# A change to a kernel

A Trainium2 kernel in raw Bass. Each change is traced through the code before it is run; then its result is given, and at the end why.

## The inputs

From the reference program:

~~~python
kernel_name = 'mk_seq_preln_d2_jaxref_r8_cf7c97'
~~~

The reference program's inputs, by name, type and shape:

~~~text
L0_attn_hidden_states: float32 [1, 1024, 512]
L0_attn_in_proj_w: float32 [10304, 512]
L0_attn_conv_weight: float32 [6144, 4]
L0_attn_conv_bias: float32 [6144]
L0_attn_dt_bias: float32 [64]
L0_attn_A_log: float32 [64]
L0_attn_D: float32 [64]
L0_attn_norm_weight: float32 [4096]
L0_attn_out_proj_w: float32 [512, 4096]
L0_ffn_gate_qweight: int32 [64, 1376]
L0_ffn_gate_scales: float32 [4, 1376]
L0_ffn_gate_qzeros: int32 [4, 172]
L0_ffn_gate_g_idx: int32 [512]
L0_ffn_up_qweight: int32 [64, 1376]
L0_ffn_up_scales: float32 [4, 1376]
L0_ffn_up_qzeros: int32 [4, 172]
L0_ffn_up_g_idx: int32 [512]
L0_ffn_down_qweight: int32 [172, 512]
L0_ffn_down_scales: float32 [10, 512]
L0_ffn_down_qzeros: int32 [10, 64]
L0_ffn_down_g_idx: int32 [1376]
L1_attn_Wq: float32 [512, 16, 32]
L1_attn_bq: float32 [16, 32]
L1_attn_Wk: float32 [512, 16, 8]
L1_attn_bk: float32 [16, 8]
L1_attn_Wv: float32 [512, 16, 8]
L1_attn_bv: float32 [16, 8]
L1_ffn_W_base: float32 [512, 512]
L1_ffn_b_base: float32 [512]
L1_ffn_W_router: float32 [8, 512]
L1_ffn_A: float32 [8, 16, 512]
L1_ffn_B: float32 [8, 512, 16]
~~~

## The kernel

This version passes the check below. Parts that the changes do not touch are left out, as marked.

~~~python
from contextlib import ExitStack
import numpy as np
import concourse.bass as bass
from concourse import mybir
F32 = mybir.dt.float32
F32R = mybir.dt.float32r
BF16 = mybir.dt.bfloat16
I32 = mybir.dt.int32
U32 = mybir.dt.uint32
ALU = mybir.AluOpType
ACT = mybir.ActivationFunctionType
AX = mybir.AxisListType
P = 128
L = 1024
D = 512
KT = D // P
# ... lines 17 to 19 left out
H = 64
HD = 64
# ... lines 22 to 26 left out
TILES = GW // P + 2
TB, TC = TILES - 2, TILES - 1
WT = TILES + KT + GW // P
RAW = 4
EPS = 1e-5
LOG_FLOOR = -87.0
PART = 3
NTHR = 63
KD = PART + PART * HG + NTHR
MASK = -32768.0
INTER = 1376
GRP = 128
NT = -(-INTER // P)
GU = D // GRP
GD = INTER // GRP
NI = NT * P
NSC = 2 * GU * NI // P
NSD = GD * D // P
NGI = 2 * D // P
NGD = NI // P
def wait(eng, sem, count):
    if isinstance(count, int) and count <= 0:
        return
# ... lines 50 to 59 stand in the diff
        last = pe.matmul(out, lhs(k)[1], rhs(k)[0], start=False, stop=(k == k_tiles - 1))
    return last
def mixer(nc, io, ctx, x_res, ident, mean_var2, rstd2, q_prep):
    def sb(name, shape, dt=F32):
        return ctx.enter_context(nc.sbuf_tensor(name, shape, dt))
    def pb(name):
        return ctx.enter_context(nc.psum_tensor(name, [P, 512], F32))
    def sem(name):
        return ctx.enter_context(nc.semaphore(name))
    xn_hi = sb("xn_hi", [P, KT, L], F32R)
    xn_lo = sb("xn_lo", [P, KT, L], F32R)
    w_raw = sb("w_raw", [P, RAW, 512])
    w_hi = sb("w_hi", [P, WT, 512], F32R)
    w_lo = sb("w_lo", [P, WT, 512], F32R)
    conv_w = sb("conv_taps", [P, G, TILES, TAPS + 1])
    norm_w = sb("norm_scale", [P, G, GW // P])
    halo = sb("halo", [P, TILES, TAPS - 1])
    conv = sb("conv", [P, 2, HALF])
    q_buf = sb("q_buf", [P, 6, GRP])
    q_index_i = sb("qi_words", [P, NGI + NGD + 1], I32)
    q_index_f = sb("qi_f", [P, NGI + NGD])
    xbc = sb("xbc", [P, TILES, L])
# ... lines 82 to 114 left out
    p_tile, p_gate, p_d0, p_d1 = pb("p_tile"), pb("p_gate"), pb("p_d0"), pb("p_d1")
    p_x, p_in, p_y, p_gb = pb("p_x"), pb("p_in"), pb("p_y"), pb("p_gb")
# ... lines 117 to 119 left out
    s_x = [sem(f"s_x{i}") for i in range(NC)]
    s_ident, s_const = sem("s_ident"), sem("s_const")
    s_raw = [sem(f"s_raw{i}") for i in range(RAW)]
    s_dl = [sem("s_dl0"), sem("s_dl1")]
    s_parts = sem("s_parts")
    s_dconst = sem("s_dconst")
    ln_st, ln_var, ln_rs, ln_xn, ln_tr, ln_hi, ln_lo = (sem(f"ln_{k}") for k in "abcdefg")
    dt_mm, dt_ve, dt_ac, dt_tp = (sem(f"dt_{k}") for k in ("mm", "ve", "ac", "tp"))
    s_split_dt = sem("s_split_dt")
    s_q_in, s_q_ve, s_q_out = sem("s_q_in"), sem("s_q_ve"), sem("s_q_out")
    l2_st, l2_var, l2_rs = (sem(f"l2_{k}") for k in ("st", "var", "rs"))
    s_xt, s_gb, s_d, s_prj, s_gate, s_zt, s_out, s_inter, s_intra, s_stn = (
        sem(f"pe_{k}") for k in ("xt", "gb", "d", "prj", "gate", "zt", "out", "inter", "intra", "stn"))
    s_xs, s_e, s_cin, s_xc, s_sg, s_zhi, s_ss, s_whi = (
        sem(f"act_{k}") for k in ("xs", "e", "cin", "xc", "sg", "zhi", "ss", "whi"))
    s_head = sem("ve_head")
    s_gm, s_m, s_tap, s_zlo, s_res, s_t, s_y, s_z, s_stu, s_v, s_wloo = (
        sem(f"ve_{k}") for k in ("gm", "m", "tap", "zlo", "res", "t", "y", "z", "stu", "v", "wloo"))
    s_xdt, s_xw, s_xd, s_std, s_txd, s_rs, s_wlo = (
        sem(f"pool_{k}") for k in ("xdt", "xw", "xd", "std", "txd", "rs", "wlo"))
# ... lines 140 to 163 left out
    def heads(k, c):
        return head_g[:, k, c, :].unsqueeze(2).broadcast_to([P, HG, HD])
# ... lines 166 to 187 left out
    def _(sp):
        for c in range(NC):
            sp.dma_start(x_res[:, c, :], io["x"][c * P:(c + 1) * P, :]).then_inc(s_x[c], 16)
            if c == 0:
                sp.dma_start(ident[:], io["ident"]).then_inc(s_ident, 16)
# ... lines 193 to 198 left out
        sp.dma_start(d_b[:], io["d"].broadcast_to([P, H])).then_inc(s_const, 16)
# ... lines 200 to 262 left out
    def _(pool):
        def group(g, last):
            for c in range(NC):
                n = g * NC + c
                st = g * (NC - 1) + c
                if c > 0:
                    pool.wait_ge(s_stu, n)
                    pool.tensor_tensor(by_head(state_dec[:]), by_head(state[:]), heads(ETOT, c), ALU.mult)\
# ... lines 271 to 275 left out
                pool.tensor_tensor(by_head(x_w[:]), by_head(xs[:, c % 2, :]), heads(DTW, c), ALU.mult)\
                    .then_inc(s_xw, 1)
                wait(pool, s_intra, n)
                pool.tensor_tensor(by_head(x_dt[:]), by_head(xs[:, c % 2, :]), heads(DT, c), ALU.mult)\
# ... lines 280 to 283 left out
                pool.tensor_tensor(by_head(x_d[:]), by_head(xs[:, c % 2, :]),
                                   d_g[:].unsqueeze(2).broadcast_to([P, HG, HD]), ALU.mult)\
# ... lines 286 to 290 left out
                if c > 0:
                    pool.wait_ge(s_t, st)
                    pool.wait_ge(s_xd, n + 1)
                    pool.tensor_tensor(y[:, c % 2, :], y[:, c % 2, :], x_d[:], ALU.add).then_inc(s_txd, 1)
# ... lines 295 to 323 left out
    def _(act):
        def w_round(g, w):
            n = g * WT + w
            act.wait_ge(s_raw[w % RAW], 16 * (g * len(range(w % RAW, WT, RAW)) + w // RAW + 1))
            if w < TILES + KT:
                act.activation(w_hi[:, w, :], w_raw[:, w % RAW, :], ACT.Copy).then_inc(s_whi, 1)
# ... lines 330 to 342 left out
        def z_round(m):
            act.wait_ge(s_zt, m + 1)
            act.activation(zt_hi[:].rearrange("p k t -> p (k t)"), p_in[:], ACT.Copy).then_inc(s_zhi, 1)
# ... lines 346 to 349 left out
        def group(g, last):
            for c in range(NC):
# ... lines 352 to 359 left out
                act.activation(xs[:, c % 2, :], p_x[:], ACT.Copy).then_inc(s_xs, 1)
# ... lines 361 to 390 left out
        for c in range(NC):
            act.wait_ge(ln_tr, c + 1)
            act.activation(xn_hi[:, :, c * P:(c + 1) * P], (p_x, p_in)[c % 2][:].rearrange("p (k t) -> p k t", k=KT),
                           ACT.Copy).then_inc(ln_hi, 1)
# ... lines 395 to 427 left out
    def _(ve):
        def tile_taps(T, g, j, hf, steps, bank=None):
# ... lines 430 to 432 left out
            for k in steps:
# ... lines 434 to 436 left out
                if k < TAPS - 1:
                    tap = TAPS - 2 - k
                    sh = TAPS - 1 - tap
                    ve.scalar_tensor_tensor(out=conv[:, s, sh:], in0=p[:, 0:HALF - sh],
                                            scalar=conv_w[:, bass.ds(g, 1), j, tap],
                                            in1=conv[:, s, sh:], op0=ALU.mult, op1=ALU.add).then_inc(s_tap, 1)
                elif hf == 0:
                    ve.tensor_copy(halo[:, j, :], p[:, HALF - TAPS + 1:]).then_inc(s_tap, 1)
                else:
                    tap = k - TAPS + 1
                    sh = TAPS - 1 - tap
                    ve.scalar_tensor_tensor(out=conv[:, s, 0:sh], in0=halo[:, j, tap:],
                                            scalar=conv_w[:, bass.ds(g, 1), j, tap],
                                            in1=conv[:, s, 0:sh], op0=ALU.mult, op1=ALU.add).then_inc(s_tap, 1)
# ... lines 451 to 455 left out
        def z_rest(m):
            ve.wait_ge(s_zhi, m + 1)
            ve.tensor_tensor(zt_lo[:].rearrange("p k t -> p (k t)"), p_in[:],
                             zt_hi[:].rearrange("p k t -> p (k t)").bitcast(F32), ALU.subtract).then_inc(s_zlo, 1)
        def residual(m, c):
# ... lines 461 to 463 left out
            ve.scalar_tensor_tensor(out=x_res[:, c, :], in0=p_y[:], scalar=g_rstd[:, c % 2:c % 2 + 1],
                                    in1=x_res[:, c, :], op0=ALU.mult, op1=ALU.add).then_inc(s_res, 1)
        def w_rest(g, w):
            ve.wait_ge(s_whi, g * WT + w + 1)
            raw, hi, lo = w_raw[:, w % RAW, :], w_hi[:, w, :].bitcast(F32), w_lo[:, w, :]
            if w < TILES + KT:
                ve.tensor_tensor(lo, raw, hi, ALU.subtract).then_inc(s_wloo, 1)
            else:
                ve.scalar_tensor_tensor(out=lo, in0=raw, scalar=norm_w[:, bass.ds(g, 1), w - TILES - KT],
                                        in1=hi, op0=ALU.mult, op1=ALU.subtract).then_inc(s_wloo, 1)
# ... lines 474 to 478 left out
        def variance_of(chunks):
            ve.wait_ge(l2_var, NC - 1 if chunks.stop < NC else NC + 1)
            ve.tensor_scalar(rstd2[:, chunks], mean_var2[:, chunks, 1], EPS, None, ALU.add).then_inc(l2_var, 1)
        def small_operands():
# ... lines 483 to 491 left out
            ve.tensor_tensor(q_rest, q_raw, q_parts[0], ALU.subtract).then_inc(s_q_ve, 1)
            ve.tensor_scalar(q_zero1, q_zero4, 1.0, None, ALU.add).then_inc(s_q_ve, 1)
            ve.tensor_tensor(q_index_f[:], q_index_f[:], q_index, ALU.add).then_inc(s_q_ve, 1)
# ... lines 495 to 500 left out
            ve.tensor_tensor(q_rest, q_rest, q_parts[1], ALU.subtract).then_inc(s_q_ve, 1)
            ve.wait_ge(s_q_ve, 11)
            ve.tensor_copy(q_parts[2], q_rest).then_inc(s_q_ve, 1)
        def group(g, last):
# ... lines 505 to 509 left out
            ve.tensor_scalar(d_g[:], d_b[:, bass.ds(g * HG, HG)], 1.0, None, ALU.mult).then_inc(s_head, 1)
            for c in range(NC):
# ... lines 512 to 519 left out
                ve.tensor_tensor(gm, p_gb[:, 0:P], tri[:], ALU.mult).then_inc(s_gm, 1)
# ... lines 521 to 553 left out
                if c > 0:
                    ve.wait_ge(s_std, st)
                    ve.tensor_tensor(state[:], p_x[:], state_dec[:], ALU.add).then_inc(s_stu, 1)
# ... lines 557 to 564 left out
                if c > 0:
                    ve.wait_ge(s_txd, st)
                    ve.tensor_tensor(y[:, c % 2, :], y[:, c % 2, :], p_y[:], ALU.add).then_inc(s_y, 1)
                else:
# ... lines 569 to 571 left out
                    ve.tensor_tensor(y[:, c % 2, :], x_d[:], p_y[:], ALU.add).then_inc(s_y, 1)
# ... lines 573 to 575 left out
                ve.tensor_tensor(z[:], y[:, c % 2, :], gate[:], ALU.mult).then_inc(s_z, 1)
# ... lines 577 to 581 left out
        def ln_rest(c):
            ve.wait_ge(ln_hi, c + 1)
            ve.tensor_tensor(xn_lo[:, :, c * P:(c + 1) * P], (p_x, p_in)[c % 2][:].rearrange("p (k t) -> p k t", k=KT),
                             xn_hi[:, :, c * P:(c + 1) * P].bitcast(F32), ALU.subtract).then_inc(ln_lo, 1)
        for c in range(NC + 3):
# ... lines 587 to 599 left out
            if c < NC:
                ve.wait_ge(ln_var, 2 * c + 1)
                ve.tensor_scalar(rstd[:, c:c + 1], mean_var[:, c, 1:2], EPS, None, ALU.add).then_inc(ln_var, 1)
# ... lines 603 to 611 left out
        for a in range(2):
            rows = slice(a * H, (a + 1) * H)
# ... lines 614 to 617 left out
        ve.tensor_scalar(t_w, t_e, 1.0, None, ALU.add).then_inc(dt_ve, 1)
        ve.wait_ge(dt_ve, 5)
        ve.tensor_scalar(t_dt, t_w, -1.0, None, ALU.add).then_inc(dt_ve, 1)
        ve.tensor_scalar(t_v, t_v, 0.0, None, ALU.max).then_inc(dt_ve, 1)
        ve.wait_ge(dt_ve, 7)
        ve.tensor_tensor(t_dt, t_e, t_dt, ALU.subtract).then_inc(dt_ve, 1)
        ve.wait_ge(dt_ve, 8)
        ve.wait_ge(dt_ac, 5)
        ve.tensor_tensor(t_dt, t_dt, t_rem, ALU.mult).then_inc(s_split_dt, 1)
        ve.wait_ge(s_split_dt, 3)
        ve.tensor_tensor(t_dt, t_dt, t_r, ALU.add).then_inc(dt_ve, 1)
        ve.tensor_scalar(head_c[:, 2:3], head_c[:, 3:4], -1.0, None, ALU.mult).then_inc(dt_ve, 1)
        ve.wait_ge(dt_ve, 10)
        ve.tensor_tensor(t_dt, t_dt, t_v, ALU.add).then_inc(ln_st, 1)
        ve.wait_ge(ln_st, NC + 1)
        ve.tensor_scalar(t_a, t_dt, head_c[:, 2:3], LOG_FLOOR, ALU.mult, ALU.max).then_inc(ln_st, 1)
        ve.wait_ge(ln_st, NC + 2)
        ve.wait_ge(s_split_dt, 2)
        ve.tensor_tensor_scan(t_cum, t_mask, t_a, 0.0, ALU.mult, ALU.add).then_inc(ln_st, 1)
        ve.wait_ge(ln_st, NC + 3)
        cum_c = t_cum.rearrange("p (c t) -> p c t", t=P)
        ve.tensor_tensor(t_rem.rearrange("p (c t) -> p c t", t=P), cum_c[:, :, P - 1:P].broadcast_to([P, CH, P]),
                         cum_c, ALU.subtract).then_inc(dt_ve, 1)
        ve.tensor_copy(t_parts[0], t_cum).then_inc(dt_ve, 1)
        ve.wait_ge(dt_ve, 12)
        ve.tensor_tensor(t_r, t_cum, t_parts[0], ALU.subtract).then_inc(ln_st, 1)
# ... lines 644 to 646 left out
        ve.tensor_tensor(t_parts[2], t_r, t_parts[1], ALU.subtract).then_inc(dt_ve, 1)
# ... lines 648 to 656 left out
        ve.tensor_tensor(dtw_t[:], dtw_t[:], dt_t[:], ALU.mult).then_inc(dt_ve, 1)
# ... lines 658 to 670 left out
    def _(pe):
        def conv_tile(T, g, j, hf, bank=None):
# ... lines 673 to 683 left out
        def z_transpose(m):
            pe.wait_ge(s_z, m + 1)
            for k in range(GW // P):
                mm = pe.transpose(p_in[:, k * P:(k + 1) * P], z[:, k * P:(k + 1) * P], ident[:])
            mm.then_inc(s_zt, 1)
# ... lines 689 to 706 left out
        def group(g, last):
            for c in range(NC):
# ... lines 709 to 715 left out
                for j in range(GW // P):
                    mm = pe.transpose(p_x[:, j * P:(j + 1) * P], xbc[:, j, cs], ident[:])
                mm.then_inc(s_xt, 1)
# ... lines 719 to 731 left out
                for k, p in enumerate((p_d0, p_d1)):
                    mm = pe.matmul(p[:], d_lhs[:, c % 2, :], d_rhs[:, c % 2, k * 512:(k + 1) * 512],
                                   start=True, stop=True)
                mm.then_inc(s_d, 1)
# ... lines 736 to 759 left out
                for h in range(HG):
                    mm = pe.matmul(p_y[:, h * HD:(h + 1) * HD], em[:, c % 2, h * P:(h + 1) * P],
                                   x_dt[:, h * HD:(h + 1) * HD], start=True, stop=True)
                mm.then_inc(s_intra, 1)
# ... lines 764 to 766 left out
        for c in range(NC):
            pe.wait_ge(ln_xn, c + 1)
            wait(pe, ln_lo, c - 1)
            for k in range(KT):
                mm = pe.transpose((p_x, p_in)[c % 2][:, k * P:(k + 1) * P], xnt[:, c % 2, k * P:(k + 1) * P], ident[:])
            mm.then_inc(ln_tr, 1)
# ... lines 773 to 782 left out
        for src, dst in ((t_dt, p_gate), (t_cum, p_y), (t_rem, p_gb), (None, p_d0)):
            for b in range(CH):
                rows_c = src[:, b * P:(b + 1) * P] if src is not None \
                    else t_cum[:, (b + 1) * P - 1:(b + 1) * P].broadcast_to([P, P])
                mm = pe.transpose(dst[:, b * P:(b + 1) * P], rows_c, ident[:])
            mm.then_inc(dt_tp, 1)
# ... lines 789 to 801 left out
def swiglu_up(nc, io, ctx, x_res, h_hi, h_ring, h_rows, h_put, wd_hi, wd_lo, ident, mean_var, rstd, q_prep, early):
    def sb(name, shape, dt=F32):
        return ctx.enter_context(nc.sbuf_tensor(name, shape, dt))
    def pb(name):
        return ctx.enter_context(nc.psum_tensor(name, [P, 512], F32))
    def sem(name):
        return ctx.enter_context(nc.semaphore(name))
# ... lines 809 to 815 left out
    h_lo = sb("h_rest", [P, 2, HALF], F32R)
    rows = h_lo.bitcast(F32)
# ... lines 818 to 830 left out
    f_zero = sem("f_zero")
    f_gu, f_d, f_shift, f_scales, f_scales_d, f_hot = (
        sem(f"f_{k}") for k in ("gu", "d", "shift", "scales", "scales_d", "hot"))
    ln_xn, ln_tr, ln_hi, ln_lo = (sem(f"fln_{k}") for k in "abcd")
    s_q = [sem(f"f_q{m}") for m in range(3)]
    s_dq, s_g, s_u = (sem(f"f_pe_{k}") for k in ("dq", "g", "u"))
    s_unp, s_wz, s_wf, s_h = (sem(f"f_ve_{k}") for k in ("unp", "wz", "wf", "h"))
    s_hi, s_ga, s_hh, s_lo, s_lod = sem("f_act_hi"), sem("f_act_ga"), sem("f_act_hh"), sem("f_pool_lo"), sem("f_ve_lod")
    s_hl = [sem("f_pool_hl0"), sem("f_pool_hl1")]
# ... lines 840 to 856 left out
    def _(sp):
# ... lines 858 to 861 left out
        def put_h(t, hf):
# ... lines 863 to 865 left out
            sp.dma_start(h_rows[bass.ds(row, P), hf * HALF + c0:(hf + 1) * HALF], h_lo[:, hf, c0:].bitcast(F32))\
                .then_inc(h_put[hf], 16)
        index = {k: q_prep[k].rearrange("p n -> (p n)").unsqueeze(0) for k in ("gi_gu", "gi_d")}
        sp.dma_start(row_of[:], io["row_of"]).then_inc(f_gu, 16)
        sp.dma_start(gi_gu, index["gi_gu"].broadcast_to([PART * GU, 2 * D])).then_inc(f_gu, 16)
# ... lines 871 to 877 left out
        sp.dma_start(gi_d0, index["gi_d"][:, 0:L].broadcast_to([PART * GD, L])).then_inc(f_d, 16)
        sp.dma_start(gi_d1, index["gi_d"][:, L:NI].broadcast_to([PART * GD, NI - L])).then_inc(f_d, 16)
        sp.wait_ge(f_zero, 3)
        sp.dma_start(sc_d[0:PART * GD, :], q_prep["sc_d"].rearrange("k p n -> (k p n)")
                     .rearrange("(r n) -> r n", n=D)).then_inc(f_scales_d, 16)
# ... lines 883 to 889 left out
        with sp.Fori(2, NT) as t:
# ... lines 891 to 895 left out
        for t in range(NT - 2, NT):
# ... lines 897 to 899 left out
    def _(pool):
        def rest(t, m, slot):
            pool.wait_ge(s_hi, 3 * t + m + 1)
            pool.tensor_tensor(w_lo[:, m, :], wf[:, slot, :], w_hi[:, m, :].bitcast(F32), ALU.subtract)\
# ... lines 904 to 908 left out
        def h_rest(t, hf, dst, c0, n):
            pool.tensor_tensor(dst, g_act[:, hf, c0:c0 + n].rearrange("p (s k) -> p s k", k=P),
                               h_hi[:, bass.ds(t, 1), hf * HALF + c0:hf * HALF + c0 + n]
                               .rearrange("p a (s k) -> p (a s) k", k=P).bitcast(F32), ALU.subtract)\
# ... lines 913 to 915 left out
        def tile(t, odd):
# ... lines 917 to 920 left out
            wait(pool, h_put[0], 16 * t)
# ... lines 922 to 925 left out
            wait(pool, h_put[1], 16 * t)
# ... lines 927 to 929 left out
    def _(act):
        def round_w(t, m, slot):
# ... lines 932 to 935 left out
            act.activation(dest(wd_hi, w_hi, t, m), wf[:, slot, :], ACT.Copy).then_inc(s_hi, 1)
# ... lines 937 to 940 left out
        def h_round(t, hf):
            act.wait_ge(s_h, 2 * t + hf + 1)
            act.activation(h_hi[:, bass.ds(t, 1), half_of(hf)].rearrange("p a t -> p (a t)"), g_act[:, hf, :], ACT.Copy)\
                .then_inc(s_hh, 1)
        for c in range(NC):
            act.wait_ge(ln_tr, c + 1)
            act.activation(xn_hi[:, :, c * P:(c + 1) * P], p_n[c][:].rearrange("p (k t) -> p k t", k=KT),
                           ACT.Copy).then_inc(ln_hi, 1)
# ... lines 949 to 966 left out
    def _(ve):
        def dequant(t, m, slot):
# ... lines 969 to 978 left out
            ve.tensor_tensor(wf[:, slot, :], q[:, m, :], p_z[slot][:], ALU.subtract).then_inc(s_wz, 1)
            ve.wait_ge(s_wz, u + 1)
            ve.tensor_tensor(wf[:, slot, :], wf[:, slot, :], p_s[slot][:], ALU.mult).then_inc(s_wf, 1)
        def norm_rows(c):
            wait(ve, ln_tr, c - 1)
            ve.tensor_scalar(rows[:, c % 2, :], x_res[:, c, :], mean_var[:, c, 0:1], rstd[:, c:c + 1],
                             ALU.subtract, ALU.mult).then_inc(ln_xn, 1)
        def norm_rest(c):
            ve.wait_ge(ln_hi, c + 1)
            ve.tensor_tensor(xn_lo[:, :, c * P:(c + 1) * P], p_n[c][:].rearrange("p (k t) -> p k t", k=KT),
                             xn_hi[:, :, c * P:(c + 1) * P].bitcast(F32), ALU.subtract).then_inc(ln_lo, 1)
# ... lines 990 to 1013 left out
        def down_rest(t, slot):
            ve.wait_ge(s_hi, 3 * t + 3)
            ve.tensor_tensor(wd_lo[:, bass.ds(t, 1), :].rearrange("p a n -> p (a n)"), wf[:, slot, :],
                             dest(wd_hi, w_hi, t, 2).bitcast(F32), ALU.subtract).then_inc(s_lod, 1)
        def inner(t, hf):
            ve.wait_ge(s_u, 2 * t + hf + 1)
            ve.wait_ge(s_ga, 2 * t + hf + 1)
            ve.tensor_tensor(g_act[:, hf, :], p_u[hf][:], g_act[:, hf, :], ALU.mult).then_inc(s_h, 1)
# ... lines 1022 to 1032 left out
    def _(pe):
        def spread(t, m, slot):
# ... lines 1035 to 1043 left out
            for k in range(KT):
                r = slice(m * D + k * P, m * D + (k + 1) * P)
                pe.matmul(p_z[slot][:, k * P:(k + 1) * P], hot_gu[0:GU, r], words, start=True, stop=True)
            for k in range(KT):
                r = slice(m * D + k * P, m * D + (k + 1) * P)
                mm = pe.matmul(p_s[slot][:, k * P:(k + 1) * P], hot_gu[:, r], sc_gu[:, cols], start=True, stop=True)
            mm.then_inc(s_dq, 1)
        def product(t, m, hf):
# ... lines 1052 to 1055 left out
            three_pass(pe, p[hf][:],
# ... lines 1057 to 1059 left out
        def transpose_rows(c):
# ... lines 1061 to 1063 left out
            for k in range(KT):
                mm = pe.transpose(p_n[c][:, k * P:(k + 1) * P], rows[:, c % 2, k * P:(k + 1) * P], ident[:])
            mm.then_inc(ln_tr, 1)
# ... lines 1067 to 1093 left out
DH = 16
HQ = 32
HK = 8
REP = HQ // HK
QW = DH * HK
KVW = DH * HK
QKV = QW + 2 * KVW
D_VE_SCORE, D_VE_VALUE = 10, 11
E = 8
RANK = 16
ER = E * RANK
LORA_SCALE = 2.0
def token_tiles(nc, io, ctx, x_res, h_hi, h_ring, h_rows, h_put, wd_hi, wd_lo, ident, prod, wkv_raw, w_in):
    def sb(name, shape, dt=F32):
        return ctx.enter_context(nc.sbuf_tensor(name, shape, dt))
    def pb(name):
        return ctx.enter_context(nc.psum_tensor(name, [P, 512], F32))
    def sem(name):
        return ctx.enter_context(nc.semaphore(name))
    n2_hi, n2_lo = sb("n2_hi", [P, KT, P], F32R), sb("n2_lo", [P, KT, P], F32R)
    n3_hi, n3_lo = sb("n3_hi", [P, KT, P], F32R), sb("n3_lo", [P, KT, P], F32R)
    hw_hi, hw_lo = sb("hw_hi", [P, P], F32R), sb("hw_lo", [P, P], F32R)
    qkv_hi, qkv_lo = sb("qkv_hi", [P, KT, QKV], F32R), sb("qkv_lo", [P, KT, QKV], F32R)
    wb_hi, wb_lo = sb("wb_hi", [P, KT, D], F32R), sb("wb_lo", [P, KT, D], F32R)
    wa_hi, wa_lo = sb("wa_hi", [P, KT, ER + E], F32R), sb("wa_lo", [P, KT, ER + E], F32R)
    wl_hi, wl_lo = sb("wl_hi", [P, D], F32R), sb("wl_lo", [P, D], F32R)
    wq_sum = sb("wq_sum", [P, KT, QW])
# ... lines 1121 to 1129 stand in the diff
    den = sb("score_sum", [P, DH])
    o = sb("att_out", [P, DH, HK])
    st2, st3 = sb("t_st2", [P, 6]), sb("t_st3", [P, 6])
    mv2, mv3 = sb("t_mv2", [P, 2]), sb("t_mv3", [P, 2])
    rs2, rs3 = sb("t_rs2", [P, 2]), sb("t_rs3", [P, 2])
    shift2 = sb("t_shift2", [P, 2])
    zero = sb("t_zero", [P, 1])
    m_half = sb("t_m_half", [P, 1])
    m8, w8, w8b, expert = (sb(f"route_{k}", [P, E]) for k in ("m8", "w8", "w8b", "iota"))
    i8 = sb("route_i8", [P, E], U32)
    sel = sb("route_sel", [P, 2])
# ... lines 1141 to 1175 stand in the diff
        return ((qkv_hi[:, :, 0:QW], qkv_lo[:, :, 0:QW], wq_sum[:]),
                (qkv_hi[:, :, QW:], qkv_lo[:, :, QW:], wkv_raw[:]),
                (wa_hi[:], wa_lo[:], wa_raw[:]),
                (wl_hi[:], wl_lo[:], wl_raw[:]),
                (flat(wb_hi[:]), flat(wb_lo[:]), prod[:]))
    def pipeline(step, first=0):
        for i in range(first, NC + 3):
            step(i)
    def live(c):
        return not isinstance(c, int) or 0 <= c < NC
# ... lines 1186 to 1202 stand in the diff
        def step(i):
            if 0 < i < NC - 1:
                load_h(i + 1)
            if live(i - 3):
                sp.wait_ge(v_fin, i - 2)
                sp.dma_start(io["out"][bass.ds((i - 3) * P, P), :], out_t[:]).then_inc(s_store, 16)
        pipeline(step)
        sp.wait_ge(s_store, 16 * NC)
    @block.gpsimd
    def _(pool):
        pool.memset(m_half[:], -0.5).then_inc(c_pool, 1)
        pool.memset(zero[:], 0.0).then_inc(c_pool, 1)
        def w_rest(n):
            hi, lo, raw = weights()[n]
            pool.wait_ge(w_hi_s, n + 1)
            pool.tensor_tensor(lo, raw, hi.bitcast(F32), ALU.subtract).then_inc(w_lo_s, 1)
        w_rest(0)
        w_rest(1)
        def step(i):
# ... lines 1222 to 1229 stand in the diff
                    .then_inc(g_lo2, 1)
# ... lines 1231 to 1238 stand in the diff
                pool.tensor_tensor(rs2[:, 1:2], rs2[:, 0:1], m_half[:], ALU.pow).then_inc(g_rs2, 1)
                pool.wait_ge(g_rs2, 3 * i + 1)
                pool.tensor_tensor(shift2[:, 0:1], mv2[:, 0:1], rs2[:, 1:2], ALU.mult).then_inc(g_rs2, 1)
# ... lines 1242 to 1255 stand in the diff
        for n, (hi, lo, raw) in enumerate(weights()):
            if n == 0:
                act.wait_ge(w_sum, 1)
            if n == 1:
                act.wait_ge(w_in[1], 16)
            if n == 2:
                act.wait_ge(w_in[3], 32)
            if n == 4:
                act.wait_ge(w_wb, 16)
            act.activation(hi, raw, ACT.Copy).then_inc(w_hi_s, 1)
        def step(i):
            b, c, d = i - 1, i - 2, i - 3
            if live(b):
                act.wait_ge(s_t2, b + 1)
                wait(act, s_b, b)
                wait(act, g_lo2, b)
                if b == 0:
                    act.wait_ge(w_lo_s, 1)
                act.activation(flat(n2_raw[:]), p_t2[:], ACT.Copy).then_inc(a_n2, 1)
                act.activation(flat(n2_hi[:]), p_t2[:], ACT.Copy).then_inc(a_n2, 1)
            if live(d):
# ... lines 1277 to 1282 stand in the diff
                act.activation(flat(n3_hi[:]), p_t3[:], ACT.Copy).then_inc(a_n3, 1)
# ... lines 1284 to 1289 stand in the diff
                act.wait_ge(v_rt, 7 * c + 1)
                act.activation(rt[:, 0:1], m8[:, 0:1], ACT.Exp, scale=-1.0, bias=m8[:, 1:2]).then_inc(a_rt, 1)
            if live(b):
                act.wait_ge(v_den, 4 * b + 3)
                act.activation(flat(s[:]), flat(s[:]), ACT.Exp, scale=1.0 / float(np.sqrt(DH))).then_inc(a_exp, 1)
        pipeline(step)
    @block.vector
    def _(ve):
# ... lines 1298 to 1305 stand in the diff
            ve.bn_aggr(mv[:], st[:]).then_inc(count, 1)
            ve.wait_ge(count, 3 * c + 2)
            ve.tensor_scalar(rs[:, 0:1], mv[:, 1:2], EPS, None, ALU.add).then_inc(count, 1)
        def step(i):
            b, c, d = i - 1, i - 2, i - 3
            k = 7 * c
# ... lines 1312 to 1318 stand in the diff
                ve.wait_ge(g_m2, c + 1)
                ve.tensor_reduce(flat(o[:]), prod[:].rearrange("p (n e) -> p n e", e=DH), AX.X, ALU.add)\
                    .then_inc(v_att, 1)
            if live(d):
                ve.wait_ge(a_hw, d + 1)
                ve.tensor_tensor(hw_lo[:], p_t4[:, 0:P], hw_hi[:].bitcast(F32), ALU.subtract).then_inc(v_lo4, 1)
            if live(c):
                ve.wait_ge(v_att, 3 * (c + 1))
                ve.tensor_tensor(o[:], o[:], den[:].unsqueeze(2).broadcast_to([P, DH, HK]), ALU.mult).then_inc(v_x3, 1)
                ve.wait_ge(v_x3, 2 * c + 1)
                x = x_tile(c).rearrange("p (n r) -> p n r", r=REP)
                ve.tensor_tensor(x, x, flat(o[:]).unsqueeze(2).broadcast_to([P, QW, REP]), ALU.add).then_inc(v_x3, 1)
                ve.wait_ge(v_x3, 2 * (c + 1))
                layer_stats(x_tile(c), st3, mv3, rs3, v_ln3, c)
            if live(i):
                ve.wait_ge(s_a, i + 1)
                ve.tensor_tensor(x_tile(i), x_tile(i), p_a[:], ALU.add).then_inc(v_add, 1)
            if live(c):
                ve.wait_ge(g_rs3, c + 1)
                wait(ve, s_t3, c)
                ve.tensor_scalar(rows3[:], x_tile(c), mv3[:, 0:1], rs3[:, 1:2], ALU.subtract, ALU.mult).then_inc(v_n3, 1)
            if live(i):
                ve.wait_ge(v_add, i + 1)
                layer_stats(x_tile(i), st2, mv2, rs2, v_ln2, i)
            if live(c):
                ve.wait_ge(a_n3, c + 1)
# ... lines 1345 to 1359 stand in the diff
                ve.max(m8[:], lg).then_inc(v_rt, 1)
                ve.wait_ge(v_rt, k + 1)
                ve.max_index(i8[:], m8[:], lg).then_inc(v_rt, 1)
                ve.wait_ge(v_rt, k + 2)
                ve.tensor_copy(sel[:], i8[:, 0:2]).then_inc(v_rt, 1)
            if live(b):
                ve.wait_ge(v_m1, b + 1)
                ve.wait_ge(g_m1, b + 1)
                ve.tensor_reduce(flat(s[:]), prod[:].rearrange("p (n h) -> p n h", h=HK), AX.X, ALU.add).then_inc(v_den, 1)
                ve.wait_ge(v_den, 4 * b + 1)
                ve.tensor_reduce(mx[:], s[:], AX.X, ALU.max).then_inc(v_den, 1)
                ve.wait_ge(v_den, 4 * b + 2)
                ve.tensor_tensor(s[:], s[:], mx[:].unsqueeze(2).broadcast_to([P, DH, DH]), ALU.subtract)\
                    .then_inc(v_den, 1)
            if live(c):
                ve.wait_ge(a_rt, c + 1)
                ve.tensor_scalar(rt[:, 1:2], rt[:, 0:1], 1.0, None, ALU.add).then_inc(v_rt, 1)
                ve.wait_ge(v_rt, k + 4)
                ve.reciprocal(rt[:, 2:3], rt[:, 1:2]).then_inc(v_rt, 1)
                ve.tensor_scalar(w8b[:], expert[:], sel[:, 1:2], rt[:, 0:1], ALU.is_equal, ALU.mult).then_inc(v_rt, 1)
                ve.wait_ge(v_rt, k + 6)
                ve.scalar_tensor_tensor(out=w8[:], in0=expert[:], scalar=sel[:, 0:1], in1=w8b[:],
                                        op0=ALU.is_equal, op1=ALU.add).then_inc(v_rt, 1)
                ve.wait_ge(v_rt, k + 7)
                ve.tensor_scalar(w8b[:], w8[:], rt[:, 2:3], LORA_SCALE, ALU.mult, ALU.mult).then_inc(v_hw, 1)
                ve.wait_ge(v_hw, 2 * c + 1)
                ve.tensor_tensor(hw[:].rearrange("p (e r) -> p e r", e=E), p_r[:, 0:ER].rearrange("p (e r) -> p e r", e=E),
                                 w8b[:].unsqueeze(2).broadcast_to([P, E, RANK]), ALU.mult).then_inc(v_hw, 1)
# ... lines 1388 to 1390 left out
        ve.tensor_tensor(lo, raw, hi.bitcast(F32), ALU.subtract).then_inc(w_lo_b, 1)
# ... lines 1392 to 1394 left out
    def _(pe):
        def down(i, k0, k1):
            hi, lo = h_hi[:, :, i * P:(i + 1) * P], h_ring[:, i % 2, :, :]
            for k in range(k0, k1):
                for n, (x, w) in enumerate(((hi, wd_hi), (hi, wd_lo), (lo, wd_hi))):
                    mm = pe.matmul(p_a[:], x[:, k, :], w[:, k, :], start=(k == 0 and n == 0),
                                   stop=(k == NT - 1 and n == 2))
            return mm
        NT_FIRST = 3
        def down_start(i):
            if live(i):
                wait(pe, s_hl[i % 2], 16 * (i // 2))
                wait(pe, v_add, i)
                down(i, 0, NT_FIRST)
        def step(i):
            b, c, d = i - 1, i - 2, i - 3
            if live(i) and i > 0:
                down(i, NT_FIRST, NT_FIRST + (NT - NT_FIRST) // 2)
            if live(b):
                pe.wait_ge(a_rows2, b + 1)
                wait(pe, a_n2, 2 * b)
                for k in range(KT):
                    mm = pe.transpose(p_t2[:, k * P:(k + 1) * P], rows2[:, k * P:(k + 1) * P], ident[:])
                mm.then_inc(s_t2, 1)
            if live(i) and i > 0:
                down(i, NT_FIRST + (NT - NT_FIRST) // 2, NT).then_inc(s_a, 1)
            if live(d):
                pe.wait_ge(v_hw, 2 * (d + 1))
# ... lines 1423 to 1435 stand in the diff
                    if n == 2:
                        pe.wait_ge(v_lo4, d + 1)
                    mm = pe.matmul(p_c[:], x[:], w[:], start=False, stop=(n == 2))
                mm.then_inc(s_dl, 1)
            if live(c):
                pe.wait_ge(v_n3, c + 1)
                wait(pe, v_lo3, c)
                for k in range(KT):
                    mm = pe.transpose(p_t3[:, k * P:(k + 1) * P], rows3[:, k * P:(k + 1) * P], ident[:])
                mm.then_inc(s_t3, 1)
            down_start(i + 1)
            if live(c):
                pe.wait_ge(a_n3, c + 1)
                wait(pe, v_hw, 2 * c)
                if c == 0:
                    pe.wait_ge(w_lo_s, 4)
                    pe.wait_ge(w_lo_b, 1)
                three_pass(pe, p_r[:, 0:ER + E], lambda k: (n3_hi[:, k, :], n3_lo[:, k, :]),
# ... lines 1454 to 1462 stand in the diff
        pipeline(step)
def program(nc, io):
    with ExitStack() as outer:
        def sb(ctx, name, shape, dt=F32):
            return ctx.enter_context(nc.sbuf_tensor(name, shape, dt))
        x_res = sb(outer, "x_res", [P, NC, D])
        ident = sb(outer, "identity", [P, P])
        mean_var = sb(outer, "mean_var2", [P, NC, 2])
        rstd = sb(outer, "rstd2", [P, NC])
        q_prep = {k: nc.dram_tensor(f"q_{k}", shape, dt, kind="Internal").ap() for k, shape, dt in (
            ("sc_gu", [PART, P, NSC], BF16), ("sc_d", [PART, P, NSD], BF16), ("zp_gu", [P, NSC], BF16),
            ("zp_d", [P, NSD], BF16), ("gi_gu", [P, NGI], F32), ("gi_d", [P, NGD], F32))}
        with ExitStack() as ctx:
            mixer(nc, io, ctx, x_res, ident, mean_var, rstd, q_prep)
        with ExitStack() as held:
            h_hi = sb(held, "h_hi", [P, NT, L], F32R)
            h_ring = sb(held, "h_ring", [P, 2, NT, P], F32R)
            h_rows = nc.dram_tensor("h_lo_rows", [NT * P, L], F32, kind="Internal").ap()
            h_put = [held.enter_context(nc.semaphore(f"h_put{hf}")) for hf in range(2)]
            w_in = [held.enter_context(nc.semaphore(f"t_in{k}")) for k in range(4)]
            prod = sb(held, "prod", [P, DH * DH * HK])
            wkv_raw = sb(held, "wkv_raw", [P, KT, 2 * KVW])
            early = ((prod[:], io["wq"], w_in[0]), (wkv_raw[:].rearrange("p a b -> p (a b)"), io["wkv"], w_in[1]))
            wd_hi = sb(held, "wd_hi", [P, NT, D], F32R)
            wd_lo = sb(held, "wd_lo", [P, NT, D], F32R)
            with ExitStack() as ctx:
                swiglu_up(nc, io, ctx, x_res, h_hi, h_ring, h_rows, h_put, wd_hi, wd_lo, ident, mean_var, rstd,
                          q_prep, early)
            with ExitStack() as ctx:
                token_tiles(nc, io, ctx, x_res, h_hi, h_ring, h_rows, h_put, wd_hi, wd_lo, ident, prod, wkv_raw, w_in)
def layouts(v):
    f = {k: np.ascontiguousarray(np.asarray(a)) for k, a in v.items()}
    io = {"x": f["L0_attn_hidden_states"].reshape(L, D)}
# ... lines 1496 to 1504 left out
    ow = f["L0_attn_out_proj_w"].reshape(D, G, GW // P, P).transpose(1, 2, 3, 0)
# ... lines 1506 to 1514 left out
    io["ident"] = np.eye(P, dtype=np.float32)
    io["tri"] = np.triu(np.ones((P, P), np.float32))
    t = np.arange(P)
    thr = 2 * np.arange(1, NTHR + 1)
    lhs = np.zeros((KD, P), np.float32)
    lhs[:PART] = 1
    lhs[PART + PART * HG:] = t[None] >= thr[:, None]
# ... lines 1522 to 1526 left out
    io["d_lhs"] = lhs.astype(np.dtype("bfloat16"))
# ... lines 1528 to 1532 left out
    gu = [np.repeat(pad(f[f"L0_ffn_{m}_qweight"], NI, 1), 8, axis=0).reshape(KT, P, NT, P).transpose(2, 1, 0, 3)
          .reshape(NT, P, 512) for m in ("gate", "up")]
    dn = np.repeat(pad(f["L0_ffn_down_qweight"], NI // 8, 0), 8, axis=0).reshape(NT, P, D)
    io["q"] = np.stack([gu[0], gu[1], dn], axis=1).reshape(3 * NT, P, 512)
# ... lines 1537 to 1551 left out
    io["wkv"] = by_row(np.concatenate([f["L1_attn_Wk"].reshape(D, -1), f["L1_attn_Wv"].reshape(D, -1)], axis=1))
    io["bq"] = f["L1_attn_bq"].reshape(1, -1)
    io["bkv"] = np.concatenate([f["L1_attn_bk"].reshape(-1), f["L1_attn_bv"].reshape(-1)]).reshape(1, -1)
    io["wb"] = by_row(f["L1_ffn_W_base"].T)
    io["b_base"] = f["L1_ffn_b_base"].reshape(1, -1)
    io["wa"] = by_row(np.concatenate([f["L1_ffn_A"].reshape(ER, D), f["L1_ffn_W_router"]], axis=0).T)
    io["wl"] = f["L1_ffn_B"].transpose(0, 2, 1).reshape(ER, D)
    io["expert"] = np.arange(E, dtype=np.float32).reshape(1, E)
    return {k: np.ascontiguousarray(a) for k, a in io.items()}
def kernel(**inputs):
# ... lines 1562 to 1565 left out
    io = {k: nc.dram_tensor(k, a.shape, mybir.dt.from_np(a.dtype), kind="ExternalInput").ap()
          for k, a in arrays.items()}
    io["out"] = nc.dram_tensor("out", (L, D), F32, kind="ExternalOutput").ap()
    program(nc, io)
    r = run_bass_kernel_spmd(nc, [arrays], core_ids=[0])
    return r.results[0]["out"].reshape(1, L, D)
~~~

## The check

Each version is built for the chip and then run in the instruction-level simulator with its race detector on. The run must end, and the outputs must be finite and agree with the reference within bounds. A version can fail by a data race, a semaphore race, a deadlock, NaN or inf, wrong values, a read of memory that it has not written, or a refusal by the build. The simulator fills memory that was never written with NaN and refuses most reads of bytes that still belong to an earlier tile.

## Change 1, to the kernel above

~~~diff
--- before.py
+++ after.py
@@ -50,10 +50,10 @@
     eng.wait_ge(sem, count)
 def at(eng, value):
     return value if isinstance(value, int) else eng.snap(value)
-def three_pass(pe, out, lhs, rhs, k_tiles, lo_ready=None):
+def three_pass(pe, out, lhs, rhs, k_tiles, lo_ready=None, start=True):
     for k in range(k_tiles):
         for n in range(2):
-            pe.matmul(out, lhs(k)[0], rhs(k)[n], start=(k == 0 and n == 0), stop=False)
+            pe.matmul(out, lhs(k)[0], rhs(k)[n], start=(start and k == 0 and n == 0), stop=False)
     if lo_ready:
         lo_ready()
     for k in range(k_tiles):
@@ -1121,9 +1121,11 @@
     n2_raw = wq_sum
     wa_raw = sb("wa_raw", [P, KT, ER + E])
     wl_raw = sb("wl_raw", [P, D])
-    b_qkv = sb("b_qkv", [P, QKV])
-    b_base = sb("b_base_rows", [P, D])
-    rows2, rows3 = sb("rows2", [P, D]), sb("rows3", [P, D])
+    b_two = sb("bias_two", [2, QKV + D], F32R)
+    ones = sb("ones_two", [2, P], F32R)
+    rows = sb("rows23", [P, 2, D])
+    rows2, rows3 = rows[:, 0, :], rows[:, 1, :]
+    b_raw, b_rest = rows[0:2, :, :].rearrange("p a n -> p (a n)")[:, 0:QKV + D], prod[0:2, 0:QKV + D]
     qkv = sb("qkv", [P, QKV])
     s = sb("scores", [P, DH, DH])
     mx = sb("score_max", [P, DH])
@@ -1141,35 +1143,37 @@
     rt = sb("route_rt", [P, 3])
     hw = sb("hw", [P, ER])
     out_t = sb("out_t", [P, D])
-    bq_raw = out_t
-    p_a, p_t2, p_t3, p_t4, p_b, p_c, p_r = (pb(f"t_p_{k}") for k in ("a", "t2", "t3", "t4", "b", "c", "r"))
+    bq_raw = out_t[0:2, :]
+    p_a, p_t2, p_t3, p_t4, p_c, p_r = (pb(f"t_p_{k}") for k in ("a", "t2", "t3", "t4", "c", "r"))
+    p_b = [pb("t_p_b0"), pb("t_p_b1")]
     s_hl = [sem("t_hl0"), sem("t_hl1")]
     w_wb, w_sum, w_hi_s, w_lo_s, w_lo_b, c_pool = (
         sem(f"t_{k}") for k in ("wb", "sum", "whi", "wlo", "wlob", "cpool"))
     s_a, s_t2, s_t3, s_t4, s_b, s_r, s_c, s_dl = (
         sem(f"t_pe_{k}") for k in ("a", "t2", "t3", "t4", "b", "r", "c", "dl"))
-    a_n2, a_n3, a_hw, a_exp, a_rt, a_rows2 = (
-        sem(f"t_act_{k}") for k in ("n2", "n3", "hw", "exp", "rt", "rows2"))
-    g_lo2, g_m1, g_m2, g_rs2, g_rs3, g_xb = (
-        sem(f"t_pool_{k}") for k in ("lo2", "m1", "m2", "rs2", "rs3", "xb"))
-    v_add, v_ln2, v_qkv, v_m1, v_den, v_att, v_x3, v_ln3, v_n3, v_lo3, v_rt, v_hw, v_lo4, v_fin = (
-        sem(f"t_ve_{k}") for k in ("add", "ln2", "qkv", "m1", "den", "att", "x3", "ln3",
+    a_n2, a_n3, a_hw, a_exp, a_rt, a_rows2, a_qkv = (
+        sem(f"t_act_{k}") for k in ("n2", "n3", "hw", "exp", "rt", "rows2", "qkv"))
+    g_lo2, g_m1, g_m2, g_rs2, g_rs3 = (
+        sem(f"t_pool_{k}") for k in ("lo2", "m1", "m2", "rs2", "rs3"))
+    w_bias = sem("t_bias")
+    v_add, v_ln2, v_m1, v_den, v_att, v_x3, v_ln3, v_n3, v_lo3, v_rt, v_hw, v_lo4, v_fin = (
+        sem(f"t_ve_{k}") for k in ("add", "ln2", "m1", "den", "att", "x3", "ln3",
                                    "n3", "lo3", "rt", "hw", "lo4", "fin"))
     s_store = sem("t_store")
     def flat(ap):
         return ap.rearrange("p a b -> p (a b)")
     def x_tile(c):
         return x_res[:, bass.ds(c, 1), :].rearrange("p a n -> p (a n)")
-    def score_product(eng, d0, d1):
+    def score_product(eng, q_from, d0, d1):
         n = d1 - d0
-        q = qkv[:, d0 * HK:d1 * HK].rearrange("p (d h) -> p d h", h=HK).unsqueeze(2).broadcast_to([P, n, DH, HK])
+        q = q_from[:, d0 * HK:d1 * HK].rearrange("p (d h) -> p d h", h=HK).unsqueeze(2).broadcast_to([P, n, DH, HK])
         k = qkv[:, QW:QW + KVW].rearrange("p (e h) -> p e h", h=HK).unsqueeze(1).broadcast_to([P, n, DH, HK])
         o4 = prod[:, d0 * DH * HK:d1 * DH * HK].rearrange("p (d e h) -> p d e h", e=DH, h=HK)
         return eng.tensor_tensor(o4, q, k, ALU.mult)
-    def value_product(eng, d0, d1):
+    def value_product(eng, v_from, d0, d1):
         n = d1 - d0
         a = s[:, d0:d1, :].unsqueeze(2).broadcast_to([P, n, HK, DH])
-        v = qkv[:, QW + KVW:QKV].rearrange("p (e h) -> p h e", h=HK).unsqueeze(1).broadcast_to([P, n, HK, DH])
+        v = v_from[:, QW + KVW:QKV].rearrange("p (e h) -> p h e", h=HK).unsqueeze(1).broadcast_to([P, n, HK, DH])
         o4 = prod[:, d0 * DH * HK:d1 * DH * HK].rearrange("p (d h e) -> p d h e", h=HK, e=DH)
         return eng.tensor_tensor(o4, a, v, ALU.mult)
     def weights():
@@ -1186,17 +1190,17 @@
     block = ctx.enter_context(nc.Block())
     @block.sync
     def _(sp):
-        sp.dma_start(bq_raw[:], io["bq"].broadcast_to([P, DH * HQ])).then_inc(w_in[2], 16)
-        sp.dma_start(b_qkv[:, QW:], io["bkv"].broadcast_to([P, 2 * KVW])).then_inc(w_in[2], 16)
+        for hf in range(2):
+            sp.wait_ge(h_put[hf], 16 * NT)
+        sp.dma_start(bq_raw, io["bq"].broadcast_to([2, DH * HQ])).then_inc(w_in[2], 16)
+        sp.dma_start(b_raw[:, QW:QKV], io["bkv"].broadcast_to([2, 2 * KVW])).then_inc(w_in[2], 16)
         sp.dma_start(expert[:], io["expert"].broadcast_to([P, E])).then_inc(w_in[2], 16)
-        sp.dma_start(b_base[:], io["b_base"].broadcast_to([P, D])).then_inc(w_in[2], 16)
+        sp.dma_start(b_raw[:, QKV:], io["b_base"].broadcast_to([2, D])).then_inc(w_in[2], 16)
         sp.dma_start(flat(wa_raw[:]), io["wa"]).then_inc(w_in[3], 16)
         sp.dma_start(wl_raw[:], io["wl"]).then_inc(w_in[3], 16)
-        sp.wait_ge(w_sum, 1)
+        sp.wait_ge(w_bias, 6)
         sp.dma_start(prod[:], io["wb"]).then_inc(w_wb, 16)
         def load_h(c):
-            for hf in range(2):
-                sp.wait_ge(h_put[hf], 16 * NT)
             wait(sp, s_a, c - 1)
             sp.dma_start(h_ring[:, c % 2, :, :].bitcast(F32), h_rows.rearrange("(t p) n -> p t n", p=P)[:, :, c * P:(c + 1) * P])\
                 .then_inc(s_hl[c % 2], 16)
@@ -1222,8 +1226,8 @@
             b, c = i - 1, i - 2
             if live(c):
                 pool.wait_ge(a_exp, c + 1)
-                pool.wait_ge(v_den, 4 * c + 3)
-                value_product(pool, D_VE_VALUE, DH).then_inc(g_m2, 1)
+                pool.wait_ge(v_den, 4 * (c + 1))
+                value_product(pool, qkv, D_VE_VALUE, DH).then_inc(g_m2, 1)
             if live(b):
                 pool.wait_ge(a_n2, 2 * (b + 1))
                 pool.tensor_tensor(flat(n2_lo[:]), flat(n2_raw[:]), flat(n2_hi[:]).bitcast(F32), ALU.subtract)\
@@ -1231,8 +1235,6 @@
             if live(c):
                 pool.wait_ge(v_ln3, 3 * (c + 1))
                 pool.tensor_tensor(rs3[:, 1:2], rs3[:, 0:1], m_half[:], ALU.pow).then_inc(g_rs3, 1)
-                pool.wait_ge(v_n3, c + 1)
-                pool.tensor_tensor(x_tile(c), x_tile(c), b_base[:], ALU.add).then_inc(g_xb, 1)
             if i < NC:
                 pool.wait_ge(v_ln2, 3 * (i + 1))
                 wait(pool, a_rows2, i)
@@ -1242,14 +1244,13 @@
                 pool.wait_ge(g_rs2, 3 * i + 2)
                 pool.tensor_tensor(shift2[:, 1:2], zero[:], shift2[:, 0:1], ALU.subtract).then_inc(g_rs2, 1)
             if live(b):
-                pool.wait_ge(v_qkv, b + 1)
+                pool.wait_ge(a_qkv, b + 1)
                 wait(pool, v_att, 3 * b)
-                score_product(pool, D_VE_SCORE, DH).then_inc(g_m1, 1)
+                score_product(pool, qkv, D_VE_SCORE, DH).then_inc(g_m1, 1)
         pool.wait_ge(c_pool, 2)
         step(0)
         w_rest(2)
         w_rest(3)
-        pool.wait_ge(w_in[2], 64)
         pipeline(step, 1)
     @block.scalar
     def _(act):
@@ -1277,6 +1278,11 @@
                 act.wait_ge(s_t4, d + 1)
                 wait(act, s_dl, d)
                 act.activation(hw_hi[:], p_t4[:, 0:P], ACT.Copy).then_inc(a_hw, 1)
+            if live(b):
+                act.wait_ge(s_b, b + 1)
+                wait(act, g_m2, b)
+                wait(act, v_att, 3 * b - 2)
+                act.activation(qkv[:], p_b[b % 2][:, 0:QKV], ACT.Copy).then_inc(a_qkv, 1)
             if live(c):
                 act.wait_ge(s_t3, c + 1)
                 wait(act, s_c, c)
@@ -1284,6 +1290,8 @@
             if live(i):
                 act.wait_ge(g_rs2, 3 * (i + 1))
                 wait(act, s_t2, i)
+                if i == 0:
+                    act.wait_ge(w_bias, 6)
                 act.activation(rows2[:], x_tile(i), ACT.Identity, scale=rs2[:, 1:2], bias=shift2[:, 1:2])\
                     .then_inc(a_rows2, 1)
             if live(c):
@@ -1298,8 +1306,17 @@
         ve.wait_ge(w_in[0], 16)
         ve.tensor_reduce(flat(wq_sum[:]), prod[:].rearrange("p (n r) -> p n r", r=REP), AX.X, ALU.add).then_inc(w_sum, 1)
         ve.wait_ge(w_in[2], 64)
-        ve.tensor_reduce(b_qkv[:, 0:QW], bq_raw[:].rearrange("p (n r) -> p n r", r=REP), AX.X, ALU.add)\
-            .then_inc(w_sum, 1)
+        ve.tensor_reduce(b_raw[:, 0:QW], bq_raw.rearrange("p (n r) -> p n r", r=REP), AX.X, ALU.add).then_inc(w_bias, 1)
+        ve.tensor_scalar(ones[:], ident[0:2, :], 0.0, 1.0, ALU.mult, ALU.add).then_inc(w_bias, 1)
+        ve.wait_ge(w_bias, 1)
+        ve.tensor_copy(b_two[:], b_raw).then_inc(w_bias, 1)
+        ve.wait_ge(w_bias, 3)
+        ve.tensor_tensor(b_rest, b_raw, b_two[:].bitcast(F32), ALU.subtract).then_inc(w_bias, 1)
+        ve.wait_ge(w_bias, 4)
+        ve.tensor_scalar(b_rest, b_rest, ident[0:2, 1:2], None, ALU.mult).then_inc(w_bias, 1)
+        ve.wait_ge(w_bias, 5)
+        ve.scalar_tensor_tensor(out=b_two[:], in0=b_two[:].bitcast(F32), scalar=ident[0:2, 0:1], in1=b_rest,
+                                op0=ALU.mult, op1=ALU.add).then_inc(w_bias, 1)
         def layer_stats(x, st, mv, rs, count, c):
             ve.bn_stats(st[:], x).then_inc(count, 1)
             ve.wait_ge(count, 3 * c + 1)
@@ -1312,7 +1329,7 @@
             if live(c):
                 ve.wait_ge(a_exp, c + 1)
                 ve.tensor_reduce(den[:], s[:], AX.X, ALU.add).then_inc(v_den, 1)
-                value_product(ve, 0, D_VE_VALUE).then_inc(v_att, 1)
+                value_product(ve, p_b[c % 2], 0, D_VE_VALUE).then_inc(v_att, 1)
                 ve.wait_ge(v_den, 4 * (c + 1))
                 ve.reciprocal(den[:], den[:]).then_inc(v_att, 1)
                 ve.wait_ge(v_att, 3 * c + 2)
@@ -1345,15 +1362,12 @@
                 ve.tensor_tensor(flat(n3_lo[:]), p_t3[:], flat(n3_hi[:]).bitcast(F32), ALU.subtract).then_inc(v_lo3, 1)
             if live(d):
                 ve.wait_ge(s_dl, d + 1)
-                ve.wait_ge(g_xb, d + 1)
                 wait(ve, s_store, 16 * d)
                 ve.tensor_tensor(out_t[:], x_tile(d), p_c[:], ALU.add).then_inc(v_fin, 1)
             if live(b):
-                ve.wait_ge(s_b, b + 1)
+                ve.wait_ge(a_qkv, b + 1)
                 wait(ve, v_att, 3 * b)
-                ve.tensor_tensor(qkv[:], p_b[:, 0:QKV], b_qkv[:], ALU.add).then_inc(v_qkv, 1)
-                ve.wait_ge(v_qkv, b + 1)
-                score_product(ve, 0, D_VE_SCORE).then_inc(v_m1, 1)
+                score_product(ve, p_b[b % 2], 0, D_VE_SCORE).then_inc(v_m1, 1)
             if live(c):
                 lg = p_r[:, ER:ER + E]
                 ve.wait_ge(s_r, c + 1)
@@ -1423,13 +1437,16 @@
                 wait(pe, v_lo4, d)
                 pe.transpose(p_t4[:, 0:P], hw[:], ident[:]).then_inc(s_t4, 1)
             if live(b):
+                wait(pe, v_att, 3 * (b - 2) + 1)
+                if b == 0:
+                    pe.wait_ge(w_bias, 6)
+                pe.matmul(p_b[b % 2][:, 0:QKV], ones[:], b_two[:, 0:QKV], start=True, stop=False)
                 pe.wait_ge(a_n2, 2 * (b + 1))
-                wait(pe, v_qkv, b)
                 if b == 0:
                     pe.wait_ge(w_lo_s, 2)
-                three_pass(pe, p_b[:, 0:QKV], lambda k: (n2_hi[:, k, :], n2_lo[:, k, :]),
+                three_pass(pe, p_b[b % 2][:, 0:QKV], lambda k: (n2_hi[:, k, :], n2_lo[:, k, :]),
                            lambda k: (qkv_hi[:, k, :], qkv_lo[:, k, :]), KT,
-                           lambda: pe.wait_ge(g_lo2, b + 1)).then_inc(s_b, 1)
+                           lambda: pe.wait_ge(g_lo2, b + 1), start=False).then_inc(s_b, 1)
             if live(d):
                 pe.wait_ge(a_hw, d + 1)
                 for n, (x, w) in enumerate(((hw_hi, wl_hi), (hw_hi, wl_lo), (hw_lo, wl_hi))):
@@ -1454,9 +1471,10 @@
                            lambda k: (wa_hi[:, k, :], wa_lo[:, k, :]), KT,
                            lambda: pe.wait_ge(v_lo3, c + 1)).then_inc(s_r, 1)
                 wait(pe, v_fin, c)
+                pe.matmul(p_c[:], ones[:], b_two[:, QKV:], start=True, stop=False)
                 for k in range(KT):
                     for n, (x, w) in enumerate(((n3_hi, wb_hi), (n3_hi, wb_lo), (n3_lo, wb_hi))):
-                        mm = pe.matmul(p_c[:], x[:, k, :], w[:, k, :], start=(k == 0 and n == 0), stop=False)
+                        mm = pe.matmul(p_c[:], x[:, k, :], w[:, k, :], start=False, stop=False)
                 mm.then_inc(s_c, 1)
         three_pass(pe, p_a[:], lambda k: (h_hi[:, k, 0:P], h_ring[:, 0, k, :]),
                    lambda k: (wd_hi[:, k, :], wd_lo[:, k, :]), NT).then_inc(s_a, 1)
~~~

### Trace

1. The hunks in order:
- `three_pass` gains `start=True`.
- `b_qkv` and `b_base` go. `b_two` [2,896] F32R, `ones` [2,128] F32R and `rows` [P,2,512] come. `b_raw` views `rows`, and `b_rest` views `prod`.
- `bq_raw` becomes `out_t[0:2, :]`. `p_b` becomes two banks. `a_qkv` and `w_bias` are added; `v_qkv` and `g_xb` go. The products take a source argument.
- SP: the `h_put` waits move to the top, the biases load to two partitions, and the `prod` load waits `w_bias` 6.
- Pool: the value product waits `v_den` 4(c+1). The `b_base` add and its `v_n3` wait go. The score product waits `a_qkv`. The `w_in[2]` wait goes.
- Act: copies `p_b[b % 2]` to `qkv`, and the first `rows2` waits `w_bias` 6.
- Vector: six bias instructions; the products read `p_b`; the `g_xb` and `s_b` waits go.
- PE: bias matmuls open the `p_b` and `p_c` groups.

2. Shapes. QW=128, KVW=128, QKV=384 and D=512, so QKV+D=896. `b_raw` is the first 896 of 1024 elements on two partitions. Columns 0:128 come from the reduce of 512 by 4, 128:384 from `bkv`, and 384:896 from `b_base`. Every element read by `tensor_copy(b_two[:], b_raw)` has a writer. `w_in[2]` still receives four DMAs, hence 64.

3. PSUM count: a, t2, t3, t4, c, r, b0, b1 is eight banks of 2 KiB, exactly the eight that the Trainium skill's PSUM page gives. SBUF: the old four buffers used 1536+2048+4096=7680 bytes; the new ones use 3584+512+4096=8192. Growth is 512 bytes, so no sum is needed.

4. Is the bias split right? After the copy, `b_two` holds the rounded value on both rows, and `b_rest = b_raw - b_two`. `ident[0:2, 1:2]` is (0,1), so `b_rest` becomes (0, rest). `ident[0:2, 0:1]` is (1,0), so `b_two` becomes (hi, 0) + (0, rest). `ones` is ident*0+1. The K=2 product gives hi+rest in every row. Both matmul operands have F32R writers and start at partition 0. Values agree.

5. Do the waits match the bias chain? The increments are reduce 1, ones 2, copy 3, subtract 4, scale 5, combine 6, all from Vector. Wait 1 precedes the copy, 3 the subtract, 4 the scale, 5 the combine. The combine reads and writes `b_two` at identical addresses after the copy has landed. `b_rest` overwrites `prod`, which the `w_sum` reduce reads; that reduce is earlier on the same strict FIFO queue, with waits on later increments between. SP overwrites `prod` after 6. Act's first `rows2` write waits 6. `rows3` is written by Vector much later.

6. Could the bias DMAs hit memory still being read by the swiglu block's outgoing `h_lo` DMAs? SP now waits `h_put[hf] >= 16 * NT` for both halves first, so its landings are ordered after them. `b_two` and `ones` are written after `w_in[2]` 64, thus also later. Pool's memsets of `m_half` and `zero` have no such wait and move by 512 bytes. The swiglu allocations that would place `h_rest` are left out; no overlap can be shown.

7. Is there a startup cycle through `w_bias`? SP issues the four bias DMAs and both weight DMAs before waiting 6. Vector needs only `w_in[0]`, `w_in[2]` and its own counts. Act needs `w_wb` for n=4, which follows. No edge returns to SP's earlier issue, so startup closes.

8. `p_b` banks. b=0 uses bank 0, b=1 bank 1, and both skip the old-reader wait (-5, -2). At b=2 PE waits `v_att` 1, the value product of tile 0, the last reader of bank 0. At b=7 it waits 16, the value product of tile 5. Act reads the bank after `s_b` b+1; Vector's score read waits `a_qkv` b+1, after Act's read completes. The value product of c=b-1 reads the opposite bank from the one PE fills and Act copies. No engine pair meets in a bank.

9. `qkv` overwrite by Act at tile b. Pool's last read of tile b-1 is the value product, covered by `g_m2` b. Vector's read of K in tile b-1 precedes its value product, covered by `v_att` 3b-2: b=1 gives 1, b=7 gives 19. New readers wait `a_qkv`.

10. Can the loop deadlock at step i? Act: n2(b), hw_hi(d), then `s_b` b+1. PE's `s_b` needs `a_n2` (just issued by Act), `g_lo2`, and the old `v_att`. Before `g_lo2` Pool does the value product of c, needing `a_exp` c+1 from Act's previous step and `v_den` 4(c+1) from Vector's first reduce. For i=2, b=1, c=0: `a_exp` 1 and `v_den` 4. PE's earlier t4 transpose needs `v_hw` 2(d+1), which Vector finished a step before. Vector's `out_t` waits `s_dl`, whose `a_hw` and `v_lo4` come earlier on Act and Vector. At i=9, b=8 is dead and only c and d remain. No cycle appears.

11. Pool lost its `v_qkv` wait. In step 1 the score product overwrites `prod`, which held raw `wb` read by Vector for `w_lo_b`. Lines around that subtract are left out. Its printed position is outside `step`; Pool also waits `v_ln2` 6 immediately earlier in step 1, meaning Vector is through tile 1's statistics. If the subtract lies between Vector's steps 0 and 1, that wait orders it. In later steps `wait(pool, v_att, 3 * b)` covers the reduce.

12. Pool lost `v_n3`. Would its next `rs3[:,1:2]` write race Vector's read? It waits `v_ln3` 3(c+1), incremented after Vector's n3 of tile c-1. Ordered. The `x_tile(c)` add and its `g_xb` wait leave together, the bias now being inside `p_c`.

13. `p_c`: PE waits `v_fin` c, then start=True with bias, then all remaining matmuls and the LoRA product start=False. `p_b` likewise passes `start=False`. By the Trainium skill's PSUM page, the opener clears the bank's bits and overwrites, and later ones add; all outputs cover the same columns. No other group shares either bank.

14. Operand legality: the Vector products take one PSUM input and one SBUF input, within the limit of one from PSUM. Pool reads only the SBUF `qkv`. Act may read PSUM. The sources are Python-indexed with integer b and c from `pipeline`.

15. Forecast: no failure is established. The riskiest new access is Vector's late read of `p_b[c % 2]` while PE fills the other bank; `wait(pe, v_att, 3 * (b - 2) + 1)` closes it. The residual risk is the unseen placement in steps 6 and 11. The version should pass.

Verdict before the run: it passes the check (chance of passing: 81 in 100).

### Result

The version passed the check.

## Why change 1 passed

A near version failed with a data race:

~~~text
RaceCondition: Single-core race (core 0)
WRITE(rows23) without proper synchronization with prior op READ(h_rest) that updates h_put1 to 176, but this WRITE only waited on h_put1 >= 160. Both are SDMA packets (numbered per (queue, engine) ring, over the whole run, in the order their producers registered them): prior is packets on HWDGE queue of SP (qSPDynamicHW) engines 0,1,2,3,4,5,6,7,8,9,10,11,12,13,14,15 (#344 on engine 0); current is packets on HWDGE queue of SP (qSPDynamicHW) engines 0,1 (#346 on engine 0): the two DMAs spray these bytes over their engines differently (or the simulator does not know which engine moves which byte  [cut]
[cut]
~~~

From that version to this one:

~~~diff
--- before.py
+++ after.py
@@ -1191,4 +1191,6 @@
     @block.sync
     def _(sp):
+        for hf in range(2):
+            sp.wait_ge(h_put[hf], 16 * NT)
         sp.dma_start(bq_raw, io["bq"].broadcast_to([2, DH * HQ])).then_inc(w_in[2], 16)
         sp.dma_start(b_raw[:, QW:QKV], io["bkv"].broadcast_to([2, 2 * KVW])).then_inc(w_in[2], 16)
@@ -1200,6 +1202,4 @@
         sp.dma_start(prod[:], io["wb"]).then_inc(w_wb, 16)
         def load_h(c):
-            for hf in range(2):
-                sp.wait_ge(h_put[hf], 16 * NT)
             wait(sp, s_a, c - 1)
             sp.dma_start(h_ring[:, c % 2, :, :].bitcast(F32), h_rows.rearrange("(t p) n -> p t n", p=P)[:, :, c * P:(c + 1) * P])\
~~~

The riskiest point is buffer reuse across blocks. `rows` and `out_t` are allocated after the up-projection block's `h_rest` is freed, yet that block's `put_h` DMAs may still be reading it. Change 1 makes SP load `bkv` and `b_base` into `b_raw`, a view of `rows23`.

This version first runs `sp.wait_ge(h_put[hf], 16 * NT)` for both halves. NT is 11, so the wait is for 176, which covers every `h_rest` read. The near version left those waits inside `load_h`, after the bias DMAs. Its message names WRITE(rows23) against the READ(h_rest) that updates `h_put1` to 176, with only 160 waited on: one put on `h_put1` was uncovered. Both DMAs sit on SP's queue, but that does not order them. The Trainium skill's DMA page says data descriptors carry no barrier and that only the full completion count is proof. The message adds that the two spray differently, on sixteen engines and on two.

The kernel before the change also loaded biases before these waits, but into `b_qkv`, `b_base` and `out_t`. Either those bytes missed `h_rest`, or those loads to 128 partitions sprayed over the engines as the puts do; neither the addresses nor the sprays are printed.

Later writers follow too: `ones`, `b_two` and the first `rows2` activation wait, through `w_in[2]` or `w_bias`, on DMAs issued after 176.

The trace in hindsight. Step 6 decided it: it asked about outgoing `h_lo` DMAs and closed the question with the moved `h_put` waits. Step 15 ranked the `p_b` read as riskiest, though the near version failed at step 6's place.

Step 7 is false in "SP issues the four bias DMAs": `bq`, `bkv` and `b_base` are three; the fourth increment of `w_in[2]` is `expert`. The 64 stands. Step 3's "so no sum is needed" does not follow: a growth of 512 bytes has to fit, and it is the build that shows it does.

Recounted and sound: 8192 against 7680 bytes, `v_att` 1 and 16 in step 8, 1 and 19 in step 9, `v_ln2` 6 in step 11.

Steps 6 (memsets beside `h_rest`) and 11 (the `w_lo_b` subtract) rested on left-out lines. The pass settles both for the simulator's race check; neither was run on a chip.

To carry over. When a change points an early DMA at a buffer that may reuse a freed block's bytes, check that its issuer first waits for, or is otherwise ordered after, the full completion count of every DMA still reading them; sharing SP's queue does not order the two when they spray these bytes over their engines differently.
